# A change to a kernel

A Trainium2 kernel in Tile for eight cores. Each change is traced through the code before it is run; then its result is given, and at the end why.

## The inputs

From the reference program:

~~~python
kernel_name = 'mk_flamingo_gated_d1_seqx_r4_1efb4c'
~~~

The reference program's inputs, by name, type and shape, before any split over the cores:

~~~text
x: bfloat16 [8, 256, 512]
ctx_512: bfloat16 [8, 256, 128]
g_xattn: bfloat16 [1]
g_ffn: bfloat16 [1]
L0_xattn_q_norm_w: bfloat16 [512]
L0_xattn_k_norm_w: bfloat16 [128]
L0_xattn_w_out: bfloat16 [512, 512]
L0_ffn_A: bfloat16 [64, 16, 512]
L0_ffn_B: bfloat16 [64, 512, 16]
L0_ffn_W: bfloat16 [512, 512]
L0_ffn_bias: bfloat16 [512]
~~~

## The kernel

This version passes the check below.

~~~python
import contextlib
import math
import numpy as np
import ml_dtypes
import concourse.bass as bass
import concourse.tile as tile
from concourse import mybir
from concourse.libnrt import PhysicalAddress, get_dma_mask_from_physical, logical_to_physical_core_id
BF = mybir.dt.bfloat16
F16 = mybir.dt.float16
F32 = mybir.dt.float32
ALU = mybir.AluOpType
ACTF = mybir.ActivationFunctionType
ENG = mybir.EngineType
T = 256
C = 512
NT = 2
HD = 32
EPS = 1e-5
def input_shard_spec():
    ax = ("core_a", "core_b", "hbm")
    return {"x": (ax, None, None), "ctx_512": (ax, None, None)}
def _consts():
    inv = 1.0 / 10000.0 ** (np.arange(0, HD, 2, dtype=np.float32) / HD)
    fr = np.outer(np.arange(T, dtype=np.float32), inv)
    emb = np.concatenate([fr, fr], -1)
    cos, sin = np.cos(emb), np.sin(emb)
    sgn = np.concatenate([-np.ones(16), np.ones(16)])
    sin = sin * sgn[None]
    cos = cos.reshape(NT, 128, HD).transpose(1, 0, 2).reshape(128, NT * HD)
    sin = sin.reshape(NT, 128, HD).transpose(1, 0, 2).reshape(128, NT * HD)
    p = np.arange(128)
    ident = np.eye(128)
    bd = (p[:, None] // 64 == p[None, :] // 64) / 16.0
    ff = (p[:, None] % 64 == np.arange(64)[None, :]) * 1.0
    cm = (p[None, :] >= p[:, None]) * 1.0
    parts = dict(cm=cm, cos=cos, sin=sin, ident=ident, bd=bd, ff=ff)
    off, o = {}, 0
    for k, v in parts.items():
        off[k] = (o, v.shape[1])
        o += v.shape[1]
    arr = np.concatenate(list(parts.values()), 1).astype(ml_dtypes.bfloat16)
    return arr, off
def kernel(tc, ins, outs):
    nc = tc.nc
    x, ctx = ins["x"], ins["ctx_512"]
    wo_d, A_d, B_d, W_d = (ins[k][:] for k in ("L0_xattn_w_out", "L0_ffn_A", "L0_ffn_B", "L0_ffn_W"))
    out = outs[0][:]
    carr, coff = _consts()
    cdram = nc.inline_tensor(carr)
    with contextlib.ExitStack() as st:
        sb = st.enter_context(tc.sbuf_pool(name="sb", bufs=1))
        wk = st.enter_context(tc.sbuf_pool(name="wk", bufs=2))
        big = st.enter_context(tc.psum_pool(name="big", bufs=2))
        one = st.enter_context(tc.psum_pool(name="one", bufs=4))
        x_sb = sb.tile([128, NT, C], BF, name="x_sb")
        cst = sb.tile([128, carr.shape[1]], BF, name="cst")
        ctx_sb = sb.tile([128, NT, 128], BF, name="ctx_sb")
        qw = sb.tile([128, C], BF, name="qw")
        kw = sb.tile([128, 128], BF, name="kw")
        g2 = sb.tile([128, 2], BF, name="g2")
        bias_b = sb.tile([128, C], BF, name="bias_b")
        w_sb = sb.tile([128, 4, C], BF, name="w_sb")
        wo_sb = sb.tile([128, 4, C], BF, name="wo_sb")
        A_sb = sb.tile([128, 8, C], BF, name="A_sb")
        B_sb = sb.tile([128, 8200], BF, name="B_sb")
        mine = [sb.tile([128, C], BF, name=f"mine{t}") for t in range(NT)]
        recv = [sb.tile([128, 8, n], BF, name=f"recv{i}") for i, n in enumerate((512, 256, 256))]
        outv = out.rearrange("r (t p) c -> p r t c", p=128)
        st.enter_context(tc.manual_schedule())
        xv = x[0].rearrange("(t p) c -> p t c", p=128)
        nc.sync.dma_start(out=x_sb[:, 0], in_=xv[:, 0])
        nc.scalar.dma_start(out=cst[:], in_=cdram[:, :])
        nc.sync.dma_start(out=ctx_sb[:], in_=ctx[0].rearrange("(t p) c -> p t c", p=128))
        nc.scalar.dma_start(out=kw[:], in_=ins["L0_xattn_k_norm_w"][:].partition_broadcast(128))
        nc.sync.dma_start(out=qw[:], in_=ins["L0_xattn_q_norm_w"][:].partition_broadcast(128))
        nc.sync.dma_start(out=x_sb[:, 1], in_=xv[:, 1])
        nc.scalar.dma_start(out=g2[:, 0:1], in_=ins["g_xattn"][:].partition_broadcast(128))
        nc.scalar.dma_start(out=g2[:, 1:2], in_=ins["g_ffn"][:].partition_broadcast(128))
        nc.sync.dma_start(out=wo_sb[:], in_=wo_d.rearrange("(a p) e -> p a e", p=128))
        Av = A_d.rearrange("a (rh r8) h -> rh a r8 h", rh=2)
        nc.sync.dma_start(out=A_sb[0:64], in_=Av[0])
        nc.sync.dma_start(out=A_sb[64:128], in_=Av[1])
        nc.sync.dma_start(out=w_sb[:], in_=W_d.rearrange("(a p) e -> p a e", p=128))
        nc.sync.dma_start(out=bias_b[:], in_=ins["L0_ffn_bias"][:].partition_broadcast(128))
        Bv = B_d.rearrange("a j r -> a (j r)")
        nc.sync.dma_start(out=B_sb[0:64, 8:8200], in_=Bv)
        nc.sync.dma_start(out=B_sb[64:128, 0:8192], in_=Bv)
        def cc(name):
            o, n = coff[name]
            return cst[:, o : o + n]
        ident, bd, ff = cc("ident"), cc("bd"), cc("ff")
        cosv = cc("cos").rearrange("p (t d) -> p t d", t=NT)
        sinv = cc("sin").rearrange("p (t d) -> p t d", t=NT)
        nc.scalar.preload_act_table_set("exp_and_others")
        zz = sb.tile([128, 512], BF, name="zz")
        nc.vector.memset(zz[:], 0.0)
        npw = sb.tile([128, 3], F32, name="npw")
        nc.gpsimd.memset(npw[:, 0:2], -0.5)
        nc.gpsimd.memset(npw[:, 2:3], -1.0)
        id16 = sb.tile([128, 128], F16, name="id16")
        krz = sb.tile([128, NT, 4, 128], BF, name="krz")
        vau = sb.tile([128, NT, 4, 34], BF, name="vau")
        nc.gpsimd.memset(krz[:], 0.0)
        nc.gpsimd.memset(vau[:, :, :, 32:34], 1.0)
        ssq = sb.tile([128, NT], F32, name="ssq")
        junk = sb.tile([128, 128], BF, name="junk")
        rk = sb.tile([128, NT], F32, name="rk")
        SC = 1.0 / math.sqrt(HD)
        def warm(n):
            ps = one.tile([128, 512], F32, name="tp")
            for _ in range(n):
                nc.tensor.matmul(ps[:], zz[:, 0:128], zz[:], start=True, stop=True)
        def flat(ap):
            n = len(ap.shape)
            return ap if n == 2 else ap.rearrange("p a b -> p (a b)") if n == 3 else ap.rearrange("p a b c -> p (a b c)")
        def power(dst, src, a, b):
            nc.gpsimd.tensor_scalar(dst, src, a, b, ALU.mult, ALU.add)
            nc.gpsimd.tensor_tensor(dst, dst, npw[:, 0 : dst.shape[1]], ALU.pow)
        def rot(dst, src, sn, nh):
            v = lambda a: a.rearrange("p h (s d) -> p h s d", s=2)
            for s in range(2):
                nc.vector.tensor_tensor(
                    v(dst)[:, :, s, :], v(src)[:, :, 1 - s, :], sn[:, s * 16 : s * 16 + 16].unsqueeze(1).broadcast_to([128, nh, 16]), ALU.mult
                )
        kn = sb.tile([128, NT, 4, 32], BF, name="kn")
        k1 = sb.tile([128, NT, 4, 32], BF, name="k1")
        k2 = sb.tile([128, NT, 4, 32], BF, name="k2")
        kTz = sb.tile([128, NT, 4, 128], BF, name="kTz")
        def k_path():
            nc.vector.tensor_tensor(
                kn[:].rearrange("p t a b -> p t (a b)"), ctx_sb[:], kw[:].unsqueeze(1).broadcast_to([128, NT, 128]), ALU.mult
            )
            nc.vector.tensor_tensor(k1[:], kn[:], cosv.unsqueeze(2).broadcast_to([128, NT, 4, HD]), ALU.mult)
            v = lambda a: a[:].rearrange("p t c (s d) -> p t c s d", s=2)
            for s in range(2):
                nc.vector.tensor_tensor(
                    v(k2)[:, :, :, s, :],
                    v(kn)[:, :, :, 1 - s, :],
                    sinv[:, :, s * 16 : s * 16 + 16].unsqueeze(2).broadcast_to([128, NT, 4, 16]),
                    ALU.mult,
                )
            for t in range(NT):
                kout = krz[:, t].rearrange("p a b -> p (a b)").rearrange("p (x d) -> p x d", d=32)[:, 0:16:5, :]
                nc.vector.tensor_tensor(kout, k1[:, t], k2[:, t], ALU.add)
        def k_T():
            ps = one.tile([128, 1024], BF, name="tp")
            for t in range(NT):
                for c in range(4):
                    nc.tensor.transpose(ps[:, (t * 4 + c) * 128 : (t * 4 + c) * 128 + 128], krz[:, t, c, :], ident)
            for t in range(NT):
                nc.scalar.copy(kTz[:, t].rearrange("p a b -> p (a b)"), ps[:, t * 512 : t * 512 + 512])
        qT = sb.tile([128, NT, 4, 128], BF, name="qT")
        qr_ = {}
        st_ = {}
        def q_stats(t):
            st6 = wk.tile([128, 6], F32, name="st6")
            mv_ = wk.tile([128, 2], F32, name="mv_")
            r = wk.tile([128, 1], F32, name="r")
            nc.vector.bn_stats(st6[:], x_sb[:, t, :])
            nc.vector.bn_aggr(mv_[:], st6[:])
            power(r[:], mv_[:, 1:2], 1.0 + EPS, EPS * EPS)
            st_[t] = dict(mv_=mv_, r=r)
        def q_scales(t):
            d = st_[t]
            rr = wk.tile([128, 1], F32, name="rr")
            er = wk.tile([128, 1], F32, name="er")
            nc.gpsimd.tensor_scalar(rr[:], d["r"][:], 16.0, None, ALU.min)
            nc.gpsimd.tensor_scalar(er[:], rr[:], rr[:], EPS, ALU.mult, ALU.mult)
            d.update(rr=rr, er=er)
        def q_norm(t):
            d = st_[t]
            q = wk.tile([128, 16, HD], BF, name="q")
            f = q[:].rearrange("p h d -> p (h d)")
            if t == 0:
                nc.vector.tensor_scalar(f, x_sb[:, t, :], d["mv_"][:, 0:1], d["r"][:], ALU.subtract, ALU.mult)
            else:
                mr = wk.tile([128, 1], F32, name="mr")
                nc.gpsimd.tensor_scalar(mr[:], d["mv_"][:, 0:1], d["r"][:], -1.0, ALU.mult, ALU.mult)
                nc.scalar.activation(f, x_sb[:, t, :], ACTF.Identity, scale=d["r"][:], bias=mr[:])
            d["q"] = q
        def q_rope(t):
            q = st_[t]["q"]
            qn = wk.tile([128, 16, HD], BF, name="qn")
            q1 = wk.tile([128, 16, HD], BF, name="q1")
            q2 = wk.tile([128, 16, HD], BF, name="q2")
            qr = wk.tile([128, C], BF, name="qr")
            f = lambda a: a[:].rearrange("p h d -> p (h d)")
            nc.vector.tensor_tensor(f(qn), f(q), qw[:], ALU.mult)
            nc.vector.tensor_tensor(q1[:], qn[:], cosv[:, t, :].unsqueeze(1).broadcast_to([128, 16, HD]), ALU.mult)
            rot(q2[:], qn[:], sinv[:, t], 16)
            vin = lambda a: a[:].rearrange("p (c n) d -> p c n d", c=4)
            vout = qr[:].rearrange("p (n c d) -> p c n d", c=4, n=4)
            nc.vector.tensor_tensor(vout, vin(q1), vin(q2), ALU.add)
            qr_[t] = qr
        def q_T(t):
            ps = one.tile([128, 1024], BF, name="tp")
            for n in range(4):
                nc.tensor.transpose(ps[:, n * 128 : n * 128 + 128], qr_[t][:, n * 128 : n * 128 + 128], ident)
            nc.scalar.copy(qT[:, t].rearrange("p n q -> p (n q)"), ps[:, 0:512])
        tg = sb.tile([128, 2], F32, name="tg")
        def tanh_g(i):
            s = tg[:, i : i + 1]
            nc.scalar.activation(s, g2[:, i : i + 1], ACTF.Exp, scale=2.0)
            nc.gpsimd.tensor_scalar(s, s, 1.0, None, ALU.add)
            nc.gpsimd.tensor_tensor(s, s, npw[:, 2:3], ALU.pow)
            nc.gpsimd.tensor_scalar(s, s, -2.0, 1.0, ALU.mult, ALU.add)
        woT = sb.tile([128, 4, C], BF, name="woT")
        AT = sb.tile([128, 4, 8, 128], BF, name="AT")
        WT = sb.tile([128, 4, C], BF, name="WT")
        tgb = sb.tile([128, C], F32, name="tgb")
        def tr_sq(src, k2, evac):
            ps = one.tile([128, 1024], BF, name="tp")
            for k in range(2):
                for jc in range(4):
                    nc.tensor.transpose(
                        ps[:, k * 512 + jc * 128 : k * 512 + jc * 128 + 128], src[:, jc, (k2 * 2 + k) * 128 : (k2 * 2 + k) * 128 + 128], ident
                    )
            evac(ps)
        def wo_T(k2):
            def evac(ps):
                dst = woT[:, k2 * 2 : k2 * 2 + 2, :].rearrange("p a b -> p (a b)")
                if k2 == 0:
                    nc.scalar.activation(dst, ps[:], ACTF.Copy, scale=tg[:, 0:1])
                else:
                    nc.vector.tensor_scalar(dst, ps[:], tg[:, 0:1], None, ALU.mult)
            tr_sq(wo_sb, k2, evac)
        def W_T(k2):
            tr_sq(w_sb, k2, lambda ps: nc.vector.tensor_copy(WT[:, k2 * 2 : k2 * 2 + 2, :].rearrange("p a b -> p (a b)"), ps[:]))
        def A_T(hc, eng):
            ps = one.tile([128, 1024], BF, name="tp")
            for r8 in range(8):
                nc.tensor.transpose(ps[:, r8 * 128 : r8 * 128 + 128], A_sb[:, r8, hc * 128 : hc * 128 + 128], ident)
            dst = AT[:, hc].rearrange("p a b -> p (a b)")
            if eng == "v":
                nc.vector.tensor_copy(dst, ps[:])
            else:
                nc.scalar.copy(dst, ps[:])
        PT = sb.tile([128, 3, 4, 4, 128], BF, name="PT")
        def S_pair(t, kt, cp):
            u = t + kt
            ps = big.tile([128, 2, 512], F32, name="big")
            for k in range(2):
                c = cp * 2 + k
                nc.tensor.matmul(ps[:, k], kTz[:, kt, c, :], qT[:, t, :, :], start=True, stop=True)
            dst = PT[:, u, cp * 2 : cp * 2 + 2]
            nc.scalar.activation(dst.rearrange("p a n q -> p (a n q)"), flat(ps[:]), ACTF.Exp, scale=rk[:, kt : kt + 1])
            if kt == t:
                nc.vector.tensor_tensor(PT[:, u, cp * 2 + 1], PT[:, u, cp * 2 + 1], cc("cm").unsqueeze(1).broadcast_to([128, 4, 128]), ALU.mult)
                for k in range(1):
                    d = PT[:, u, cp * 2 + k]
                    nc.gpsimd.affine_select(d, d, [[0, 4], [1, 128]], ALU.is_ge, 0.0, base=0, channel_multiplier=-1)
        X_ = {}
        def PV(t):
            pso = [one.tile([128, 8, 64], F32, name="tp") for _ in range(2)]
            for h in range(16):
                c, n = divmod(h, 4)
                for kt in range(t + 1):
                    nc.tensor.matmul(
                        pso[h // 8][:, h % 8, 0:33], PT[:, t + kt, c, n, :], vau[:, kt, c, 0:33], start=kt == 0, stop=kt == t, skip_group_check=True
                    )
            O = wk.tile([128, 16, HD], BF, name="O")
            rs = wk.tile([128, 16, 1], F32, name="rs")
            for b in range(2):
                nc.vector.reciprocal(rs[:, b * 8 : b * 8 + 8], pso[b][:, :, 32:33])
                nc.vector.tensor_tensor(
                    O[:, b * 8 : b * 8 + 8, :], pso[b][:, :, 0:32], rs[:, b * 8 : b * 8 + 8].broadcast_to([128, 8, HD]), ALU.mult
                )
            ps = one.tile([128, 1024], BF, name="tp")
            for i in range(4):
                nc.tensor.transpose(ps[:, i * 128 : i * 128 + 128], O[:, i * 4 : i * 4 + 4, :].rearrange("p h d -> p (h d)"), ident)
            OT = wk.tile([128, 4, 128], BF, name="OT")
            nc.vector.tensor_copy(flat(OT[:]), ps[:, 0:512])
            X_[t] = dict(OT=OT)
        def outproj(t):
            d = X_[t]
            psX = one.tile([128, 512], F32, name="tp")
            for i in range(4):
                nc.tensor.matmul(psX[:], d["OT"][:, i, :], woT[:, i, :], start=i == 0, stop=i == 3)
            x2 = wk.tile([128, C], F32, name="x2")
            s2 = wk.tile([128, 1], F32, name="s2")
            nc.vector.scalar_tensor_tensor(x2[:], psX[:], 1.0, x_sb[:, t, :], ALU.mult, ALU.add, accum_out=s2[:])
            s2r = wk.tile([128, 1], F32, name="s2r")
            rr = st_[t]["rr"]
            nc.vector.tensor_scalar(s2r[:], s2[:], rr[:], 1.0 / 512, ALU.mult, ALU.mult)
            xc = wk.tile([128, C], F16, name="xc")
            nc.vector.tensor_scalar(xc[:], x2[:], rr[:], s2r[:], ALU.mult, ALU.subtract)
            x2b = wk.tile([128, C], F32, name="x2b")
            if t == 0:
                nc.gpsimd.tensor_scalar(tgb[:], bias_b[:], tg[:, 1:2], None, ALU.mult)
            nc.gpsimd.tensor_tensor(x2b[:], x2[:], tgb[:], ALU.add)
            ps = one.tile([128, 1024], F16, name="tp")
            for hc in range(4):
                nc.tensor.transpose(ps[:, hc * 128 : hc * 128 + 128], xc[:, hc * 128 : hc * 128 + 128], id16[:])
            xT = wk.tile([128, 4, 128], F16, name="xT")
            nc.vector.tensor_copy(flat(xT[:]), ps[:, 0:512])
            d.update(x2b=x2b, xT=xT, xc=xc)
        def r2_path(t):
            d = X_[t]
            r2 = wk.tile([128, 1], F32, name="r2")
            junk2 = wk.tile([128, C], BF, name="junk2")
            nc.scalar.activation(junk2[:], d["xc"][:], ACTF.Square, accum_out=r2[:])
            power(r2[:], r2[:], 1.0 / 512, st_[t]["er"][:])
            nc.gpsimd.tensor_tensor(r2[:], r2[:], tg[:, 1:2], ALU.mult)
            d["r2"] = r2
        def vecs(t):
            d = X_[t]
            psV = big.tile([128, 8, 128], F32, name="big")
            sq = wk.tile([128, 8, 128], BF, name="sq")
            vb = wk.tile([128, 8, 128], BF, name="vb")
            for r8 in range(8):
                for hc in range(4):
                    nc.tensor.matmul(psV[:, r8, :], AT[:, hc, r8, :], d["xT"][:, hc, :], start=hc == 0, stop=hc == 3, skip_group_check=True)
                if r8 % 4 == 3:
                    g = slice(r8 - 3, r8 + 1)
                    nc.scalar.activation(flat(sq[:, g]), flat(psV[:, g]), ACTF.Square)
            nc.scalar.copy(flat(vb[:]), flat(psV[:]))
            d.update(sq=sq, vb=vb)
        def route(t):
            d = X_[t]
            psN = one.tile([128, 64], F32, name="tp")
            for r8 in range(8):
                nc.tensor.matmul(psN[:], d["sq"][:, r8, :], ff, start=r8 == 0, stop=r8 == 7)
            top = wk.tile([128, 8], F32, name="top")
            nc.vector.max(top[:], psN[:])
            mask = wk.tile([128, 2, 64], BF, name="mask")
            nc.vector.tensor_scalar(mask[:], psN[:].unsqueeze(1).broadcast_to([128, 2, 64]), top[:, 3:4], None, ALU.is_ge)
            psM = one.tile([128, 128], BF, name="tp")
            nc.tensor.transpose(psM[:], mask[:].rearrange("p a b -> p (a b)"), ident)
            mE = wk.tile([128, 128], BF, name="mE")
            nc.vector.tensor_copy(mE[:], psM[:])
            d["mE"] = mE
            mv = wk.tile([128, 8, 128], BF, name="mv")
            for k in range(2):
                g = slice(k * 4, k * 4 + 4)
                nc.vector.tensor_tensor(mv[:, g], d["vb"][:, g], mE[:].unsqueeze(1).broadcast_to([128, 4, 128]), ALU.mult)
            d["mv"] = mv
        def base(t, halves):
            d = X_[t]
            d["psF"] = {}
            for h0, h1 in halves:
                psF = one.tile([128, 512], F32, name="tp")
                for hc in range(4):
                    nc.tensor.matmul(psF[:, h0:h1], d["xT"][:, hc, :], WT[:, hc, h0:h1], start=hc == 0, stop=False)
                d["psF"][h0] = psF
        Bs = B_sb[:, 8:8200].rearrange("p (j r) -> p j r", r=16)
        def expand(t):
            d = X_[t]
            psE = big.tile([128, 8, 128], F32, name="big")
            ub = wk.tile([128, 4, 128], BF, name="ub")
            u = wk.tile([128, 8, 128], BF, name="u")
            for k in range(2):
                g = slice(k * 4, k * 4 + 4)
                nc.tensor.matmul(psE[:, g, :], bd, d["mv"][:, g, :])
            nc.scalar.copy(flat(ub[:]), flat(psE[:, 4:8]))
            for k in range(2):
                g = slice(k * 4, k * 4 + 4)
                src = ub[:] if k else psE[:, g]
                nc.vector.tensor_tensor(u[:, g], src, d["mE"][:].unsqueeze(1).broadcast_to([128, 4, 128]), ALU.mult)
            d["u"] = u
        def delta(t, h0, h1):
            d = X_[t]
            for r8 in range(8):
                nc.tensor.matmul(d["psF"][h0][:, h0:h1], d["u"][:, r8, :], Bs[:, h0:h1, r8], start=False, stop=r8 == 7)
        def final(t, h0, h1):
            d = X_[t]
            nc.vector.scalar_tensor_tensor(mine[t][:, h0:h1], d["psF"][h0][:, h0:h1], d["r2"][:], d["x2b"][:, h0:h1], ALU.mult, ALU.add)
        def gather(col, sends, recvs):
            for arm in tc.SwitchCoreId([ENG.Pool, ENG.SP], n=128):
                rank = arm.logical % 8
                dst_phys = logical_to_physical_core_id(arm.logical - rank, arm.node_id_4, trn_type="TRN2")
                pa = PhysicalAddress.from_phys(dst_phys, node_id=arm.node_id_4)
                mask_ = get_dma_mask_from_physical(arm.pa.phys, dst_phys)
                if rank != 0:
                    eng = [e for e in range(16) if mask_ >> e & 1]
                    for s, t, h0, h1 in sends:
                        col.remote_dma(
                            recv[s][:, rank],
                            mine[t][:, h0:h1],
                            remote_sem=col.sems[s],
                            pid=pa.pnc,
                            routing_id=pa.rid,
                            dma_engine_mask=sum(1 << e for e in eng[:8]),
                        )
                else:
                    for s, t, h0, h1 in sends:
                        col.wait_entry_barrier(synchronizes=[recv[s][:]])
                        nc.sync.dma_start(out=outv[:, 0, t, h0:h1], in_=mine[t][:, h0:h1])
                    for s, t, h0, h1 in recvs:
                        col.wait_inc(col.sems[s], 7 * 8, acquire=[recv[s][:]])
                        nc.sync.dma_start(out=outv[:, 1:8, t, h0:h1], in_=recv[s][:, 1:8])
        pieces = [(0, 0, 0, 512), (1, 1, 0, 256), (2, 1, 256, 512)]
        with tc.collective(replica_groups=[list(range(8))], shared_outs=[r[:] for r in recv], sems=3) as col:
            warm(8)
            q_stats(0)
            k_path()
            nc.vector.tensor_copy(id16[:], ident)
            for t in range(NT):
                nc.scalar.activation(junk[:], ctx_sb[:, t, :], ACTF.Square, accum_out=ssq[:, t : t + 1])
            power(rk[:], ssq[:], 32.0 / 128, 32 * EPS)
            k_T()
            warm(3)
            q_norm(0)
            q_rope(0)
            q_stats(1)
            q_norm(1)
            q_T(0)
            tanh_g(0)
            tanh_g(1)
            for t in range(NT):
                nc.gpsimd.tensor_copy(vau[:, t, :, 0:32], ctx_sb[:, t, :].rearrange("p (c d) -> p c d", d=HD))
            wo_T(0)
            q_rope(1)
            S_pair(0, 0, 0)
            S_pair(0, 0, 1)
            q_T(1)
            wo_T(1)
            A_T(0, "v")
            for t in range(NT):
                q_scales(t)
            S_pair(1, 0, 0)
            PV(0)
            A_T(1, "v")
            S_pair(1, 0, 1)
            outproj(0)
            A_T(2, "s")
            A_T(3, "v")
            S_pair(1, 1, 0)
            vecs(0)
            S_pair(1, 1, 1)
            W_T(0)
            W_T(1)
            r2_path(0)
            route(0)
            PV(1)
            base(0, [(0, 512)])
            expand(0)
            outproj(1)
            delta(0, 0, 512)
            final(0, 0, 512)
            gather(col, pieces[:1], [])
            vecs(1)
            r2_path(1)
            base(1, [(0, 256), (256, 512)])
            route(1)
            expand(1)
            delta(1, 0, 256)
            final(1, 0, 256)
            gather(col, pieces[1:2], pieces[:1])
            delta(1, 256, 512)
            final(1, 256, 512)
            gather(col, pieces[2:], pieces[1:])
~~~

## The check

Each version is built for the chip and then run in the instruction-level simulator with its race detector on. The run must end, and the outputs must be finite and agree with the reference within bounds. A version can fail by a data race, a semaphore race, a deadlock, NaN or inf, wrong values, a read of memory that it has not written, or a refusal by the build. The simulator fills memory that was never written with NaN and refuses most reads of bytes that still belong to an earlier tile. Tile gives a tile its slot at its first write; tiles of one tag take their slots in the order in which the code first writes them, while other ready work may be reordered; a deadlock over slots is found when the kernel is built.

## Change 1, to the kernel above

~~~diff
--- before.py
+++ after.py
@@ -403,50 +403,51 @@
             q_norm(0)
             q_rope(0)
             q_stats(1)
+            q_T(0)
             q_norm(1)
-            q_T(0)
+            S_pair(0, 0, 0)
+            S_pair(0, 0, 1)
+            q_rope(1)
+            wo_T(0)
             tanh_g(0)
             tanh_g(1)
             for t in range(NT):
                 nc.gpsimd.tensor_copy(vau[:, t, :, 0:32], ctx_sb[:, t, :].rearrange("p (c d) -> p c d", d=HD))
-            wo_T(0)
-            q_rope(1)
-            S_pair(0, 0, 0)
-            S_pair(0, 0, 1)
             q_T(1)
             wo_T(1)
+            for t in range(NT):
+                q_scales(t)
             A_T(0, "v")
-            for t in range(NT):
-                q_scales(t)
             S_pair(1, 0, 0)
             PV(0)
+            S_pair(1, 0, 1)
             A_T(1, "v")
-            S_pair(1, 0, 1)
             outproj(0)
+            S_pair(1, 1, 0)
             A_T(2, "s")
             A_T(3, "v")
-            S_pair(1, 1, 0)
+            S_pair(1, 1, 1)
             vecs(0)
-            S_pair(1, 1, 1)
+            PV(1)
             W_T(0)
-            W_T(1)
             r2_path(0)
             route(0)
-            PV(1)
+            outproj(1)
+            W_T(1)
             base(0, [(0, 512)])
             expand(0)
-            outproj(1)
+            vecs(1)
             delta(0, 0, 512)
             final(0, 0, 512)
             gather(col, pieces[:1], [])
-            vecs(1)
             r2_path(1)
             base(1, [(0, 256), (256, 512)])
             route(1)
             expand(1)
+            gather(col, [], pieces[:1])
             delta(1, 0, 256)
             final(1, 0, 256)
-            gather(col, pieces[1:2], pieces[:1])
+            gather(col, pieces[1:2], [])
             delta(1, 256, 512)
             final(1, 256, 512)
             gather(col, pieces[2:], pieces[1:])
~~~

### Trace

1. The hunks, all inside `with tc.collective(...)`, reorder calls.
- `q_T(0)` moves ahead of `q_norm(1)` (tag `tp`, `qT`).
- `S_pair(0,0,*)` and `q_rope(1)` move up, ahead of the `vau` copies (tag `big`, `PT`).
- `wo_T(0)` moves above `tanh_g(0)`, `tanh_g(1)` (`woT`, `tg`, tag `tp`).
- `q_scales` moves above `A_T(0)` (`rr`, `er`).
- `S_pair(1,*)`, `A_T`, `vecs(0)`, `PV(1)`, `W_T` and `outproj(1)` interleave differently (tags `big`, `tp`; pool `wk`).
- `vecs(1)` moves above `delta(0)`.
- The receive of piece 0 becomes its own `gather(col, [], pieces[:1])`, ahead of `delta(1, 0, 256)`.

2. `q_T(0)` reads `qr_[0]`, set by `q_rope(0)`, which still precedes it. It does not touch `q_norm(1)`'s tiles. `q_norm(1)` needs `st_[1]` from `q_stats(1)`, which also precedes it. Closed.

3. `S_pair(0,0,cp)` reads `kTz[:, 0]` from `k_T()`, `qT[:, 0]` from `q_T(0)`, `rk` from `power(rk...)` and `cm` from `cst`. All are written earlier in the code. Its mask writes `PT[:, 0, ...]` only. The `vau` copies are first consumed by `PV(0)`, still later than their loop. Closed.

4. Does `wo_T(0)` still follow the writer of its scale? For `k2 == 0` the evacuation is `nc.scalar.activation(dst, ps[:], ACTF.Copy, scale=tg[:, 0:1])`. The tile is made by `tg = sb.tile([128, 2], F32, name="tg")`, which writes nothing. Searching for writes of `tg`: `tanh_g(i)` does `nc.scalar.activation(s, g2[:, i : i + 1], ACTF.Exp, scale=2.0)` with `s = tg[:, i : i + 1]`, then three gpsimd steps on `s`. No memset covers it; `zz`, `npw`, `krz` and `vau` are the only filled tiles.

5. The new order is `q_rope(1)`, `wo_T(0)`, `tanh_g(0)`, `tanh_g(1)`. At the time the evacuation is traced, no write to `tg` exists. Could dependency tracking pull `tanh_g(0)` ahead? Dependencies follow the traced access history: a read before a write gives a write-after-read edge, so the Exp into `tg[:, 0:1]` is held behind the Copy. Both sit on the scalar engine under `manual_schedule()`, and that queue is strict FIFO. So the read comes first, on every core.

6. What does that read meet? A tile receives its slot at its first write, and `tg` has had none, so the read is of a tile with no contents. If an address were given anyway, the bytes would be NaN, and `woT[:, 0:2]` would be NaN for `outproj(0)`. Either way the fault first met is the unwritten read itself. In the code before the change, `tanh_g(0)` and `tanh_g(1)` stood above `wo_T(0)`, so the move creates it. `wo_T(1)` also reads `tg[:, 0:1]`, but after `tanh_g(0)`, so that one is sound.

7. `q_scales` for t=0 and t=1 needs `st_[t]["r"]`, present; `rr` has 2 buffers for two live tiles. `outproj(0)` comes later. Closed.

8. Tag `big` has 2 slots. The new order of its tiles is S(1,0,0), S(1,0,1), S(1,1,0), S(1,1,1), V(0), E(0), V(1), E(1). V(1) takes V(0)'s slot, whose last readers are the Square activations and the `vb` copy of `vecs(0)`, traced earlier. E(1) takes E(0)'s slot after `expand(0)`'s reads. No cycle appears.

9. Tag `tp` has 4 slots. `PV(1)` needs `PT[:, 1]` and `PT[:, 2]`, and `S_pair(1,1,1)` now precedes it. `base(0)` holds one `psF` until `final(0)`; between them, of the PSUM tiles, only `big` tiles are first written. After that `base(1)` holds two and `route(1)` takes `psN` and `psM`: four in all. `WT` is fully written by `W_T(1)` before `base(0)`. `outproj(1)` needs `X_[1]` from `PV(1)` and `tgb` from `outproj(0)`. `vecs(1)` follows `outproj(1)`. Closed.

10. The separate receive: rank 0 waits `col.wait_inc(col.sems[0], 56, acquire=...)`. Seven senders each use eight engines, and the sends of piece 0 are issued in the earlier gather. Piece 1's `wait_entry_barrier` is not needed for piece 0 by the printed lines. Other ranks have empty loops there. No hang is shown.

11. Forecast: one certain fault, on every schedule: `wo_T(0)` reads `tg[:, 0:1]` before `tanh_g(0)` first writes it. NaN downstream would be only its consequence, so the failure is a read of never-written memory.

Verdict before the run: it reads memory that it has not written, or goes out of bounds (chance of passing: 3 in 100).

### Result

The version read memory that it had not written, or went out of bounds.

~~~text
concourse.bass_interp.WorkerFailure: Worker process crashed during simulation: 1 (exit code 1), 2 (exit code 1), 3 (exit code 1), 4 (exit code 1), 5 (exit code 1), 6 (exit code 1), 7 (exit code 1), 8 (exit code 1)
Worker 1 raised RuntimeError: Attempt to read data for sbuf tensor tg_159 (id: 35) accessed memory that's uninitialized
(The other workers' errors are in this exception's `raised`, and on stderr.)
~~~

## Trying a fix

Steps 4 to 6 found this fault: the message's `tg_159` is tile `tg`, read by `wo_T(0)` through `scale=tg[:, 0:1]` ahead of `tanh_g(0)`. The repair must put that writer first; both `tanh_g` calls go just above `wo_T(0)`, and every other move stays.

~~~diff
--- before.py
+++ after.py
@@ -409,7 +409,7 @@
             S_pair(0, 0, 1)
             q_rope(1)
-            wo_T(0)
             tanh_g(0)
             tanh_g(1)
+            wo_T(0)
             for t in range(NT):
                 nc.gpsimd.tensor_copy(vau[:, t, :, 0:32], ctx_sb[:, t, :].rearrange("p (c d) -> p c d", d=HD))
~~~

With `tanh_g(0)` traced first, the Copy in `wo_T(0)` waits for the last write of `tg[:, 0:1]`. The swap adds no tile and changes no `tp` or `big` order; the `tp` peak stays at four. What the first fault hid is the separate `gather(col, [], pieces[:1])`: seven arms are empty, and the receive of piece 0 is declared before the entry barrier of piece 1. Neither shows a hang, so passing is likely. Chance of passing: 84 in 100.

The patched version passed the check.

The run confirms that placing `tanh_g(0)` above `wo_T(0)` cures the fault; the patched version was not run on a chip. It gives up the place of `wo_T(0)` ahead of the gates. `tanh_g(0)` alone above it would also mend the read, since `wo_T(0)` reads only `tg[:, 0:1]`. The forecast's "seven arms are empty" counts one group of eight; with `n=128` and `rank = arm.logical % 8`, 112 arms are empty.

## Why change 1 failed

The deciding rule, that memory may not be read before it is written, comes from the check. Tile takes dependencies from the traced order, so a read traced first waits for no producer. Before the change these lines were protected by `tanh_g(0)` standing above `wo_T(0)`.

A chip would give wrong values too: by the code, `woT[:, 0:2]` would be scaled by leftover bytes instead of the gate. Not run.

The trace in hindsight. Steps 4 to 6 decided it.

Step 8 is false in its list: "S(1,0,0), S(1,0,1), S(1,1,0), S(1,1,1), V(0), E(0), V(1), E(1)" leaves out the two tiles of `S_pair(0, 0, 0)` and `S_pair(0, 0, 1)`, so there are ten `big` tiles, not eight. An even number is missing, so the slot parity and V(1) after V(0) stand.

Step 10's "rank 0 waits" is loose: `col.wait_inc` as written only declares the gain of 56 and holds no engine, and what waits for it is the later read of `recv[0]` by the store to `outv`. Its finding that no hang is shown stands.

The patched version passes with the same later order, so the check bears out the findings of steps 8 to 10 on slots, reordering and the separate receive.

To carry over. When calls are reordered in a Tile kernel, list for each moved call every tile its closures read, scale operands included, and check that every write whose value it needs still stands above it; check also that no reader of what the call writes now stands above the call.
